# A change to a kernel

A Trainium2 kernel in Tile for eight cores. Each change is traced through the code before it is run; then its result is given, and at the end why.

## The inputs

From the reference program:

~~~python
kernel_name = 'mk_prb_d2_jaxref_r8_b97779'
~~~

The reference program's inputs, by name, type and shape, before any split over the cores:

~~~text
L0_attn_x: bfloat16 [2, 1024, 256]
L0_attn_Wq: bfloat16 [256, 256]
L0_attn_Wk: bfloat16 [256, 256]
L0_attn_Wv: bfloat16 [256, 256]
L0_attn_Wp: bfloat16 [256, 256]
L0_attn_bp: bfloat16 [256]
L0_ffn_W_fc: bfloat16 [1024, 256]
L0_ffn_W_proj: bfloat16 [256, 1024]
L1_attn_wq_a: bfloat16 [192, 256]
L1_attn_q_a_ln_w: bfloat16 [192]
L1_attn_wq_b: bfloat16 [3072, 192]
L1_attn_wkv_a: bfloat16 [128, 256]
L1_attn_kv_a_ln_w: bfloat16 [64]
L1_attn_wkv_b: bfloat16 [4096, 64]
L1_attn_wo: bfloat16 [256, 2048]
L1_ffn_w1: bfloat16 [704, 256]
L1_ffn_w2: bfloat16 [704, 256]
L1_ffn_w3: bfloat16 [256, 704]
~~~

## The kernel

This version passes the check below.

~~~python
import numpy as np
import ml_dtypes
import concourse.bass as bass
from concourse import mybir, masks
CORES = ("core_a", "core_b", "hbm")
G = [list(range(8))]
L0_SHIFT = 50.0
L1_SHIFT = 0.0
SUM_LO, SUM_HI = 1e-31, 1e35
MASKED = -3e38
QK_SCALE = 192.0 ** -0.5
F32_EPS = 1.1920929e-07
def input_shard_spec():
    return {
        "L0_attn_x": (None, CORES, None),
        "L0_attn_Wp": (None, None),
        "L0_ffn_W_fc": (CORES, None),
        "L0_ffn_W_proj": (None, CORES),
        "L1_attn_wq_a": (CORES, None),
        "L1_attn_wkv_a": (CORES, None),
        "L1_attn_wq_b": (CORES, None),
        "L1_attn_wkv_b": (CORES, None),
        "L1_attn_wo": (None, CORES),
        "L1_ffn_w1": (CORES, None),
        "L1_ffn_w2": (CORES, None),
        "L1_ffn_w3": (CORES, None),
    }
def rope_tables():
    inv = 1.0 / 10000.0 ** (np.arange(0, 64, 2, dtype=np.float32) / 64)
    f = np.arange(1024, dtype=np.float32)[:, None] * inv[None, :]
    emb = np.concatenate([f, f], axis=-1)
    return np.cos(emb), np.sin(emb)
def core_table():
    cos, sin = rope_tables()
    tab = np.zeros((8, 128, 658), np.float32)
    ji = np.arange(128)
    for r in range(8):
        pos = 128 * (ji // 16) + 16 * r + ji % 16
        tab[r, :, 0:128] = np.tile(cos[pos].T, (2, 1))
        tab[r, :, 128:256] = np.tile(sin[pos].T, (2, 1))
        tab[r, :, 256:320] = cos[pos]
        s = sin[pos].copy()
        s[:, :32] *= -1.0
        tab[r, :, 320:384] = s
        key = np.arange(128)
        tab[r, :, 384:400] = ((16 * r + np.arange(16))[None, :] >= key[:, None])
        tab[r, :, 400] = 128 * (ji // 16) + 16 * r
        tab[r, :, 401] = ji % 16
        tab[r, :, 402:530] = (key[None, :] >= key[:, None])
        tab[r, :, 530:658] = np.eye(128)
    return tab.astype(ml_dtypes.bfloat16)
def perm_table():
    m = np.zeros((64, 128), np.float32)
    for d in range(32):
        m[2 * d, d] = 1.0
        m[2 * d + 1, 32 + d] = 1.0
        m[2 * d + 1, 64 + d] = -1.0
        m[2 * d, 96 + d] = 1.0
    return m.astype(ml_dtypes.bfloat16)
def kernel(tc, ins, outs):
    nc = tc.nc
    dt = mybir.dt.bfloat16
    f32 = mybir.dt.float32
    A = mybir.ActivationFunctionType
    ALU = mybir.AluOpType
    AX = mybir.AxisListType
    out = outs[0]
    V, S, P, T = nc.vector, nc.scalar, nc.gpsimd, nc.tensor
    tab_d = nc.inline_tensor(core_table(), name="core_tab")
    perm_d = nc.inline_tensor(perm_table(), name="perm_tab")
    iota_d = nc.inline_tensor(np.arange(1024, dtype=np.float32), name="iota_tab")
    row_d = nc.inline_tensor((np.arange(128)[:, None] + 128 * np.arange(8)[None, :]).astype(np.float32), name="row_tab")
    with tc.sbuf_pool(name="sb", bufs=1) as sb, tc.sbuf_pool(name="wk", bufs=2) as wk, \
            tc.sbuf_pool(name="pt", bufs=6) as pt, \
            tc.psum_pool(name="psS", bufs=2) as psS, tc.psum_pool(name="psA", bufs=2) as psA, \
            tc.psum_pool(name="psG", bufs=2) as psG, tc.manual_schedule():
        made = {}
        def tile(shape, name, dtype=dt):
            if name not in made:
                made[name] = sb.tile(shape, dtype, name=name)
            return made[name]
        def gps(shape, dtype=f32):
            return psG.tile(shape, dtype, name="g")
        def bcast(dst, src, pattern, kind="repeat", **kw):
            with tc.collective(replica_groups=G, shared_outs=[dst], sems=1) as cc:
                inc = cc.remote_dma_broadcast_einops(dst, src, remote_sem=cc.sems[0], **{kind: pattern}, **kw)
                cc.wait_inc(cc.sems[0], inc, acquire=[dst])
        def load(eng, shape, name, src):
            t = tile(shape, name)
            eng.dma_start(out=t[:], in_=src)
            return t
        wqkv = tile([128, 3, 2, 256], "wqkv")
        def load_w(eng, i, n):
            eng.dma_start(out=wqkv[:, i], in_=ins["L0_attn_" + n].rearrange("(c p) e -> p c e", p=128))
        wqb = ins["L1_attn_wq_b"].rearrange("(h d) r -> d h r", d=192)
        x_own = load(nc.sync, [128, 2, 256], "x_own", ins["L0_attn_x"].rearrange("b p e -> p b e"))
        ident = load(S, [128, 128], "ident", tab_d[0, :, 530:658])
        load_w(S, 0, "Wk")
        load_w(nc.sync, 1, "Wq")
        load_w(nc.sync, 2, "Wv")
        wfp = tile([128, 512], "wfp")
        nc.sync.dma_start(out=wfp[:, 0:256], in_=ins["L0_ffn_W_fc"][:, :])
        nc.sync.dma_start(out=wfp[:, 256:512].rearrange("p (c e) -> p c e", c=2), in_=ins["L0_ffn_W_proj"].rearrange("(c p) e -> p c e", p=128))
        wo = load(nc.sync, [128, 2, 256], "wo", ins["L1_attn_wo"].rearrange("(c p) e -> p c e", p=128))
        wkvb = load(nc.sync, [128, 2, 2, 64], "wkvb", ins["L1_attn_wkv_b"].rearrange("(h k d) c -> d h k c", h=2, d=128))
        wqbn = load(nc.sync, [128, 2, 192], "wqbn", wqb[0:128])
        wqbp = load(nc.sync, [64, 2, 192], "wqbp", wqb[128:192])
        perm = load(nc.sync, [64, 128], "perm", perm_d[:, :])
        qw = load(nc.sync, [96, 2], "qw", ins["L1_attn_q_a_ln_w"].rearrange("(c p) -> p c", p=96))
        wqkva = tile([40, 256], "wqkva")
        nc.sync.dma_start(out=wqkva[0:16], in_=ins["L1_attn_wkv_a"][:, :])
        nc.sync.dma_start(out=wqkva[16:40], in_=ins["L1_attn_wq_a"][:, :])
        tri = load(nc.sync, [128, 128], "tri", tab_d[0, :, 402:530])
        w12 = tile([88, 2, 256], "w12")
        nc.sync.dma_start(out=w12[:, 0], in_=ins["L1_ffn_w1"][:, :])
        nc.sync.dma_start(out=w12[:, 1], in_=ins["L1_ffn_w2"][:, :])
        w3 = load(nc.sync, [32, 704], "w3", ins["L1_ffn_w3"][:, :])
        wp = load(nc.sync, [128, 2, 256], "wp", ins["L0_attn_Wp"].rearrange("(c p) e -> p c e", p=128))
        bp = load(nc.sync, [128, 256], "bp", ins["L0_attn_bp"][:].partition_broadcast(128))
        kvw = load(nc.sync, [128, 64], "kvw", ins["L1_attn_kv_a_ln_w"][:].partition_broadcast(128))
        pid = nc.sync.partition_id()
        tab = load(nc.sync, [128, 402], "tab", tab_d[bass.ds(pid, 1), :, 0:402].rearrange("o p f -> (o p) f"))
        negh = tile([128, 4], "negh", f32)
        P.memset(negh[:], -0.5)
        hot = tile([128, 512], "hot")
        V.memset(hot[:], 0.0)
        ones = tile([128, 128], "ones")
        V.memset(ones[:], 1.0)
        heater = [psA.tile([128, 512], f32, name="acc")]
        quiet = []
        def heat(n, spare=None):
            for _ in range(0 if quiet else n):
                T.matmul(heater[0][:] if spare is None else spare[:, 0], hot[:, 0:128], hot[:], start=True, stop=True)
        heat(5)
        shift0 = tile([128, 1], "shift0", f32)
        V.memset(shift0[:], -L0_SHIFT)
        sh1 = tile([128, 1], "sh1", f32)
        V.memset(sh1[:], -L1_SHIFT)
        warm = tile([128, 1], "warm", f32)
        S.activation(warm[:], shift0[:], A.Exp)
        vtk = tile([128, 2, 16, 32], "vtk")
        Vt = tile([128, 8, 4, 32], "Vt")
        packD = tile([128, 1024], "packD")
        packC = tile([128, 192], "packC")
        def rsqrt(out_, in_):
            P.tensor_tensor(out_, in_, negh[0:in_.shape[0], 0:in_.shape[1]], ALU.pow)
        def ln_stats(x, nm):
            st = tile([128, 2, 6], nm + "st", f32)
            mv = tile([128, 2, 2], nm + "mv", f32)
            rs = tile([128, 2], nm + "rs", f32)
            for b in range(2):
                V.bn_stats(st[:, b], x[:, b])
            for b in range(2):
                V.bn_aggr(mv[:, b], st[:, b])
            V.tensor_scalar(rs[:], mv[:, :, 1], 1e-5, None, ALU.add)
            rsqrt(rs[:], rs[:])
            return mv, rs
        def ln_apply(x, y, mv, rs):
            for b in range(2):
                V.tensor_scalar(y[:, b], x[:, b], mv[:, b, 0:1], rs[:, b:b + 1], ALU.subtract, ALU.mult)
        def layernorm(x, y, nm):
            ln_apply(x, y, *ln_stats(x, nm))
        def transpose2(y, yT):
            ps = gps([128, 2, 256], dt)
            for kc in range(2):
                for b in range(2):
                    T.transpose(ps[:, kc, 128 * b:128 * b + 128], y[:, b, 128 * kc:128 * kc + 128], ident[:])
            V.tensor_copy(yT[:], ps[:])
        xm = tile([128, 2, 256], "xm")
        bcast(xm[:].rearrange("p b e -> p (b e)"), x_own[:].rearrange("p b e -> p (b e)"), "R (S i) f -> S (R i) f", "rearrange")
        wq = tile([128, 512], "wq")
        packA = tile([128, 512], "packA")
        allA = tile([128, 8, 512], "allA")
        gsum = tile([128, 4], "gsum", f32)
        gall = tile([128, 8, 4], "gall", f32)
        packB = tile([128, 80], "packB")
        allB = tile([128, 8, 2, 40], "allB")
        allD = tile([128, 8, 1024], "allD")
        allC1 = tile([128, 4, 8, 88], "allC1")
        allC2 = tile([128, 8, 6, 32], "allC2")
        wpT = tile([128, 2, 256], "wpT")
        woT = tile([128, 2, 256], "woT")
        xnm = tile([128, 2, 256], "xnm")
        xnmT = tile([128, 2, 256], "xnmT")
        h2 = tile([128, 8, 256], "h2")
        x1 = tile([128, 2, 256], "x1", f32)
        x1b = tile([128, 2, 256], "x1b", f32)
        def ternary(w, n, q, nm):
            sc = tile([128, n], nm + "sc", f32)
            scb = tile([128, n], nm + "scb")
            th = tile([128, 2, n], nm + "th")
            g = tile([128, 3, 64 * n], nm + "g")
            wv = w.rearrange("p (n k) -> p n k", k=64)
            b3 = [128, n, 64]
            gv = g[:].rearrange("p t (n k) -> p t n k", k=64)
            V.tensor_reduce(sc[:], wv, axis=AX.X, op=ALU.add, apply_absolute_value=True)
            V.tensor_scalar(scb[:], sc[:], 1.0 / 64, None, ALU.mult)
            V.tensor_scalar(scb[:], scb[:], 1e-8, None, ALU.max)
            V.tensor_scalar(th[:, 0], scb[:], 0.5, None, ALU.mult)
            V.tensor_scalar(th[:, 1], scb[:], -0.5, None, ALU.mult)
            V.tensor_tensor(gv[:, 0], wv, th[:, 0].unsqueeze(2).to_broadcast(b3), ALU.is_gt)
            V.tensor_tensor(gv[:, 1], wv, th[:, 1].unsqueeze(2).to_broadcast(b3), ALU.is_lt)
            V.tensor_tensor(gv[:, 2], gv[:, 0], gv[:, 1], ALU.subtract)
            V.tensor_tensor(q.rearrange("p (n k) -> p n k", k=64), gv[:, 2], scb[:].unsqueeze(2).to_broadcast(b3), ALU.mult)
        def transposed(dst, blocks, eng):
            ps = gps([128, 2, 256], dt)
            for kc in range(2):
                for o in range(2):
                    T.transpose(ps[:, kc, 128 * o:128 * o + 128], blocks(kc, o), ident[:])
            if eng is S:
                S.activation(dst, ps[:], A.Copy)
            else:
                V.tensor_copy(dst, ps[:])
        xT0 = tile([128, 2, 256], "xT0")
        transposed(xT0[:], lambda kc, o: x_own[:, o, 128 * kc:128 * kc + 128], V)
        mv0, rs0 = ln_stats(x_own, "ln0")
        heat(1)
        wT = tile([128, 2, 3, 256], "wT")
        def weightT(i):
            transposed(wT[:, :, i], lambda kc, o: wqkv[:, i, o, 128 * kc:128 * kc + 128], S)
        P.memset(vtk[:], 1.0)
        P.memset(packD[:, 256:1024], 0.0)
        P.memset(packC[:], 0.0)
        kvo = tile([128, 8, 2, 65], "kvo")
        P.memset(kvo[:, :, :, 64:65], 1.0)
        okc = tile([128, 2], "okc", f32)
        onecol = tile([128, 1], "onecol", f32)
        V.memset(onecol[:], 1.0)
        def count_safe(col, sums, tmp):
            V.tensor_scalar(tmp, sums, SUM_LO, None, ALU.is_ge)
            V.scalar_tensor_tensor(tmp, sums, SUM_HI, tmp, ALU.is_le, ALU.mult, accum_out=okc[:, col:col + 1])
        weightT(0)
        weightT(1)
        pkq = psS.tile([128, 2, 512], f32, name="S")
        pcs = psS.tile([128, 2, 512], f32, name="S")
        cs = tile([128, 3, 256], "cs")
        for kc in range(2):
            T.matmul(pcs[:, 0], ones[:], wT[:, kc, 0:2], start=(kc == 0), stop=(kc == 1))
        S.activation(cs[:, 0:2], pcs[:, 0].rearrange("p (k o) -> p k o", k=2), A.Copy)
        for b in range(2):
            for kc in range(2):
                T.matmul(pkq[:, b], xT0[:, kc, 128 * b:128 * b + 128], wT[:, kc, 0:2], start=(kc == 0), stop=(kc == 1))
        weightT(2)
        nmr = tile([128, 2], "nmr", f32)
        V.scalar_tensor_tensor(nmr[:], mv0[:, :, 0], -1.0, rs0[:], ALU.mult, ALU.mult)
        tb = tile([128, 2, 3, 256], "tb")
        kf = tile([128, 2, 16, 16], "kf", f32)
        ktk = tile([128, 2, 16, 32], "ktk")
        qtk = tile([128, 2, 16, 32], "qtk")
        def j16(ap):
            return ap.rearrange("p (j d) -> p j d", d=16)
        def centred(dst, src, b, i):
            V.scalar_tensor_tensor(dst, j16(src), rs0[:, b:b + 1], j16(tb[:, b, i]), ALU.mult, ALU.add)
        for b in range(2):
            V.tensor_scalar(tb[:, b, 0:2], cs[:, 0:2], nmr[:, b:b + 1], None, ALU.mult)
            centred(kf[:, b], pkq[:, b, 0:256], b, 0)
            S.activation(ktk[:, b, :, 0:16], kf[:, b], A.Copy)
            P.tensor_tensor(ktk[:, b, :, 16:32], kf[:, b], ktk[:, b, :, 0:16], ALU.subtract)
            centred(qtk[:, b, :, 0:16], pkq[:, b, 256:512], b, 1)
            S.activation(qtk[:, b, :, 16:32], qtk[:, b, :, 0:16], A.Copy)
        pv = psA.tile([128, 2, 256], f32, name="acc")
        pcv = gps([128, 256])
        for kc in range(2):
            T.matmul(pcv[:], ones[:], wT[:, kc, 2], start=(kc == 0), stop=(kc == 1))
        S.activation(cs[:, 2], pcv[:], A.Copy)
        for b in range(2):
            for kc in range(2):
                T.matmul(pv[:, b], xT0[:, kc, 128 * b:128 * b + 128], wT[:, kc, 2], start=(kc == 0), stop=(kc == 1))
        QT = tile([128, 1024], "QT")
        KT = tile([128, 1024], "KT")
        VT = tile([128, 1024], "VT")
        def heads(src, dst, j0, j1, copy, wide=False):
            ps = psS.tile([128, 2, 16, 64], dt, name="S")[:, 0] if wide else gps([128, 16, 64], dt)[:]
            for b in range(2):
                for j in range(j0, j1):
                    for hh in range(2):
                        h = 2 * b + hh
                        T.transpose(ps[32 * h:32 * h + 32, j - j0], src[64 * hh:64 * hh + 64, b, j, :],
                                    ident[64 * hh:64 * hh + 64, 64 * hh:64 * hh + 64])
            copy(dst[:].rearrange("p (t j) -> p j t", j=16)[:, j0:j1], ps[:, 0:j1 - j0])
        qwf = tile([96, 2], "qwf", f32)
        P.tensor_copy(qwf[:], qw[:])
        def prep_out():
            transposed(woT[:], lambda hd, oc: wo[:, oc, 128 * hd:128 * hd + 128], S)
            ps = gps([128, 2, 40], dt)
            for k in range(2):
                T.transpose(ps[:, k], wqkva[:, 128 * k:128 * k + 128], ident[0:40, 0:40])
            S.activation(packB[:], ps[:].rearrange("p k m -> p (k m)"), A.Copy)
        def prep_q(ck):
            ps = gps([96, 384])
            for hd in range(2):
                T.matmul(ps[:, 64 - 64 * hd:128 - 64 * hd], wqbn[:, hd, 96 * ck:96 * ck + 96], wkvb[:, hd, 0, :], start=True, stop=True)
            for hd in range(2):
                T.matmul(ps[:, 128:384].rearrange("p (k h c) -> p k h c", k=2, h=2)[:, :, hd, :],
                         wqbp[:, hd, 96 * ck:96 * ck + 96], perm[:].rearrange("p (k c) -> p k c", k=2), start=True, stop=True)
            S.activation(packD[0:96, 256 + 384 * ck:256 + 384 * ck + 384], ps[:], A.Copy, scale=qwf[:, ck:ck + 1])
        ln1 = ln_stats(xm, "ln1")
        prep_out()
        heads(qtk, QT, 0, 16, S.copy, True)
        heads(ktk, KT, 0, 8, V.tensor_copy, True)
        ln_apply(xm, xnm, *ln1)
        heads(ktk, KT, 8, 16, V.tensor_copy)
        for ck in range(2):
            prep_q(ck)
        transpose2(xnm, xnmT)
        def bg_vtk(b):
            V.tensor_scalar(tb[:, b, 2], cs[:, 2], nmr[:, b:b + 1], None, ALU.mult)
            centred(vtk[:, b, :, 0:16], pv[:, b], b, 2)
        def bg_VT():
            heads(vtk, VT, 0, 16, V.tensor_copy)
        def bg_Vt():
            for half in range(2):
                ps = gps([128, 4, 128], dt)
                for k in range(4):
                    T.transpose(ps[:, k], VT[:, 512 * half + 128 * k:512 * half + 128 * k + 128], ident[:])
                V.tensor_copy(Vt[:, 4 * half:4 * half + 4].rearrange("p k h d -> p k (h d)"), ps[:])
        def bg_packA():
            ps = gps([128, 4, 128], dt)
            for k in range(2):
                T.transpose(ps[:, k], wq[:, 128 * k:128 * k + 128], ident[:])
                T.transpose(ps[:, 2 + k], wq[:, 256 + 128 * k:384 + 128 * k], ident[:])
            V.tensor_copy(packA[:], ps[:].rearrange("p a b -> p (a b)"))
        def bg_wcomb():
            ps = gps([128, 256])
            for hd in range(2):
                T.matmul(ps[64 * hd:64 * hd + 64, :], wkvb[:, hd, 1, :], woT[:, hd, :], start=True, stop=True)
            S.activation(packD[:, 0:256], ps[:], A.Copy)
        gather = tc.collective(replica_groups=G, shared_outs=[allB[:], allA[:], allD[:], gall[:]], sems=4)
        cc = gather.__enter__()
        def share(k, dst, src):
            inc = cc.remote_dma_broadcast_einops(dst, src, remote_sem=cc.sems[k], repeat="R p f -> S p R f")
            cc.wait_inc(cc.sems[k], inc, acquire=[dst])
        w12q = tile([88, 2, 256], "w12q")
        w12g = tile([88, 2, 256], "w12g")
        w3q = tile([32, 704], "w3q")
        w3g = tile([32, 704], "w3g")
        packW = tile([128, 4, 88], "packW")
        gs1 = tile([128, 4], "gs1", f32)
        gth = tile([128, 2, 3], "gth", f32)
        ones32 = tile([128, 128], "ones32", f32)
        fr = tile([128, 2], "fr", f32)
        hold = {}
        def bg_gsum():
            V.memset(gsum[:], 0.0)
            V.memset(ones32[:], 1.0)
            V.tensor_reduce(gsum[0:88, 0:2], w12[:], axis=AX.X, op=ALU.add, apply_absolute_value=True)
            V.tensor_reduce(gsum[0:32, 2:3], w3[:], axis=AX.X, op=ALU.add, apply_absolute_value=True)
        def bg_share():
            share(2, allA[:], packA[:])
            share(0, allB[:].rearrange("p r k m -> p r (k m)"), packB[:])
            share(1, allD[:], packD[:])
        def bg_share2():
            share(3, gall[:], gsum[:])
            gather.__exit__(None, None, None)
        def bg_wpT():
            transposed(wpT[:], lambda kc, oc: wp[:, oc, 128 * kc:128 * kc + 128], V)
        def bg_gs1():
            V.tensor_reduce(gs1[:], gall[:].rearrange("p r k -> p k r"), axis=AX.X, op=ALU.add)
        def bg_gth():
            ps = gps([128, 4])
            T.matmul(ps[:], ones32[:], gs1[:], start=True, stop=True)
            V.tensor_scalar(gth[:, 0], ps[:, 0:3], 1.0 / (704 * 256), 1e-8, ALU.mult, ALU.add)
            V.tensor_scalar(gth[:, 1], gth[:, 0], -0.5, None, ALU.mult)
            V.tensor_scalar(gth[:, 0], gth[:, 0], 0.5, None, ALU.mult)
        def bg_w12():
            for i in range(2):
                V.tensor_scalar(w12g[:, i], w12[:, i], gth[0:88, 1, i:i + 1], None, ALU.is_lt)
                V.scalar_tensor_tensor(w12q[:, i], w12[:, i], gth[0:88, 0, i:i + 1], w12g[:, i], ALU.is_gt, ALU.subtract)
        def bg_w3():
            V.tensor_scalar(w3g[:], w3[:], gth[0:32, 1, 2:3], 0.5, ALU.is_lt, ALU.mult)
            V.tensor_scalar(w3q[:], w3[:], gth[0:32, 0, 2:3], 0.5, ALU.is_gt, ALU.mult)
            V.tensor_tensor(w3q[:], w3q[:], w3g[:], ALU.subtract)
        def bg_packW():
            ps = gps([128, 352], dt)
            for i in range(2):
                for kc in range(2):
                    T.transpose(ps[:, 176 * i + 88 * kc:176 * i + 88 * kc + 88], w12q[:, i, 128 * kc:128 * kc + 128], ident[0:88, 0:88])
            V.tensor_copy(packW[:].rearrange("p k m -> p (k m)"), ps[:])
        def bg_packC():
            ps = gps([128, 192], dt)
            for k in range(6):
                n = 128 if k < 5 else 64
                T.transpose(ps[0:n, 32 * k:32 * k + 32], w3q[:, 128 * k:128 * k + n], ident[0:32, 0:32])
            V.tensor_copy(packC[:, 0:160], ps[:, 0:160])
            V.tensor_copy(packC[0:64, 160:192], ps[0:64, 160:192])
        def bg_shareC():
            with tc.collective(replica_groups=G, shared_outs=[allC1[:], allC2[:]], sems=1) as cc:
                inc = 0
                for k in range(4):
                    inc += cc.remote_dma_broadcast_einops(allC1[:, k], packW[:, k], remote_sem=cc.sems[0], repeat="R p f -> S p R f")
                inc += cc.remote_dma_broadcast_einops(allC2[:].rearrange("p r k m -> p r (k m)"), packC[:], remote_sem=cc.sems[0], repeat="R p f -> S p R f")
                cc.wait_inc(cc.sems[0], inc, acquire=[allC1[:], allC2[:]])
        def bg_hid(r2):
            ps = gps([128, 2, 256])
            for u in range(2):
                r = 2 * r2 + u
                for kc in range(2):
                    T.matmul(ps[:, u], allA[:, r, 128 * kc:128 * kc + 128], xnmT[:, kc, :], start=(kc == 0), stop=(kc == 1))
            sl = slice(2 * r2, 2 * r2 + 2)
            hr = wk.tile([128, 2, 256], dt, name="hr")
            V.tensor_scalar(hr[:], ps[:], 0.0, None, ALU.max)
            V.tensor_tensor(h2[:, sl], hr[:], hr[:], ALU.mult)
        def bg_gram():
            ps = gps([128, 2, 128])
            for b in range(2):
                for r in range(8):
                    hb = h2[:, r, 128 * b:128 * b + 128]
                    T.matmul(ps[:, b], hb, hb, start=(r == 0), stop=(r == 7))
            gj = tile([128, 128], "gj", f32)
            for b in range(2):
                V.scalar_tensor_tensor(gj[:], ps[:, b], 1.0 / 1024, ident[:], ALU.mult, ALU.mult, accum_out=fr[:, b:b + 1])
            V.tensor_scalar(fr[:], fr[:], F32_EPS, None, ALU.add)
            rsqrt(fr[:], fr[:])
        def bg_proj(b):
            if b == 0:
                hold["proj"] = gps([128, 2, 256])
            ps = hold["proj"]
            for r in range(8):
                T.matmul(ps[:, b], h2[:, r, 128 * b:128 * b + 128], allA[:, r, 256:512], start=(r == 0), stop=(r == 7))
        xb = tile([128, 2, 256], "xb", f32)
        def bg_bias():
            P.tensor_tensor(xb[:], xm[:], bp[:].unsqueeze(1).to_broadcast([128, 2, 256]), ALU.add)
        def bg_x1():
            for b in range(2):
                V.scalar_tensor_tensor(x1b[:, b], hold["proj"][:, b], fr[:, b:b + 1], xb[:, b], ALU.mult, ALU.add)
        ctxS = tile([128, 8, 128], "ctxS")
        steps = [(c, kb) for c in range(2) for kb in range(4 * c + 4)]
        accs = {}
        ptiles = {}
        def scores0(s):
            c, kb = steps[s]
            o = max(0, 128 * kb - 512 * c)
            n = 512 - o
            p = pt.tile([128, 4, 512], dt, name="p")
            ptiles[s] = p
            for hp in range(2):
                st = psS.tile([128, 2, 512], f32, name="S")
                for u in range(2):
                    h = 2 * hp + u
                    T.matmul(st[:, u, 0:n], KT[32 * h:32 * h + 32, 128 * kb:128 * kb + 128],
                             QT[32 * h:32 * h + 32, 512 * c + o:512 * c + 512], start=True, stop=True)
                S.activation(p[:, 2 * hp:2 * hp + 2, 0:n], st[:, :, 0:n], A.Exp, bias=shift0[:], scale=0.25)
                if s == 11:
                    V.tensor_tensor(p[:, 2 * hp:2 * hp + 2, 0:128], p[:, 2 * hp:2 * hp + 2, 0:128],
                                    tri[:].unsqueeze(1).to_broadcast([128, 2, 128]), ALU.mult)
                elif kb >= 4 * c:
                    P.affine_select(p[:, 2 * hp:2 * hp + 2, 0:128], p[:, 2 * hp:2 * hp + 2, 0:128], pattern=[[0, 2], [1, 128]],
                                    compare_op=ALU.is_ge, fill=0.0, base=0, channel_multiplier=-1)
        def values0(s):
            c, kb = steps[s]
            o = max(0, 128 * kb - 512 * c)
            n = 512 - o
            if kb == 0:
                accs[c] = psA.tile([128, 512], f32, name="acc")
            acc = accs[c]
            p = ptiles.pop(s)
            for h in range(4):
                T.matmul(acc[32 * h:32 * h + 32, o:512], Vt[:, kb, h, :], p[:, h, 0:n],
                         start=(kb == 0), stop=(kb == 4 * c + 3))
            if kb == 4 * c + 3:
                (S.copy if c else V.tensor_copy)(ctxS[:, :, 64 * c:64 * c + 64].rearrange("p s (j i) -> p j s i", i=16),
                                                 acc[:].rearrange("p (j s i) -> p j s i", j=4, s=8))
        S_, V_ = scores0, values0
        S_(0)
        bg_wcomb()
        ternary(wfp[:], 8, wq[:], "t")
        S_(1)
        bg_vtk(0)
        bg_packA()
        bg_share()
        bg_vtk(1)
        S_(2)
        S_(3)
        bg_VT()
        S_(4)
        bg_Vt()
        S_(5)
        V_(0)
        V_(1)
        bg_hid(0)
        S_(6)
        V_(2)
        V_(3)
        bg_hid(1)
        S_(7)
        V_(4)
        bg_hid(2)
        V_(5)
        bg_gsum()
        bg_share2()
        S_(8)
        bg_hid(3)
        V_(6)
        S_(9)
        V_(7)
        bg_gram()
        S_(10)
        bg_proj(0)
        V_(8)
        S_(11)
        bg_proj(1)
        bg_gs1()
        bg_bias()
        V_(9)
        bg_wpT()
        V_(10)
        V_(11)
        bg_x1()
        heat(6)
        def exact_rows(lhsT, rhs, pos, scale, values):
            st = psS.tile([128, 2, 512], f32, name="S")
            for u in range(2):
                T.matmul(st[:, u], lhsT, rhs[u], start=True, stop=True)
            xs = pt.tile([128, 2, 512], f32, name="p")
            xpq = pt.tile([128, 2, 8, 128], dt, name="p")
            xp, xpT = xpq[:, 0], xpq[:, 1]
            mx = tile([128, 1], "mx", f32)
            V.tensor_scalar(xs[:], tile([128, 2, 512], "iota", f32)[:], pos, MASKED, ALU.is_gt, ALU.mult)
            V.tensor_tensor(xs[:], st[:], xs[:], ALU.add)
            V.tensor_reduce(mx[:], xs[:].rearrange("p u k -> p (u k)"), axis=AX.X, op=ALU.max)
            V.tensor_scalar(mx[:], mx[:], -scale, None, ALU.mult)
            S.activation(xp.rearrange("p j k -> p (j k)"), xs[:].rearrange("p u k -> p (u k)"), A.Exp, bias=mx[:], scale=scale)
            ps = gps([128, 8, 128], dt)
            for j in range(8):
                T.transpose(ps[:, j], xp[:, j], ident[:])
            V.tensor_copy(xpT, ps[:])
            ps = gps([128, values[0].shape[-1]])
            for j in range(8):
                T.matmul(ps[:], xpT[:, j], values[j], start=(j == 0), stop=(j == 7))
            return ps
        def exact0():
            nc.sync.dma_start(out=tile([128, 2, 512], "iota", f32)[:].rearrange("p u k -> p (u k)"), in_=iota_d[:].partition_broadcast(128))
            rows = load_f32(row_d)
            xo = tile([128, 4, 32], "xo")
            xr = tile([128, 1], "xr", f32)
            for qb in range(8):
                for h in range(4):
                    hs = slice(32 * h, 32 * h + 32)
                    ps = exact_rows(QT[hs, 128 * qb:128 * qb + 128], [KT[hs, 512 * u:512 * u + 512] for u in range(2)],
                                    rows[:, qb:qb + 1], 0.25, [Vt[:, j, h, :] for j in range(8)])
                    V.reciprocal(xr[:], ps[:, 16:17])
                    V.tensor_scalar(xo[:, h], ps[:], xr[:], None, ALU.mult)
                ps = gps([128, 128], dt)
                T.transpose(ps[:], xo[:].rearrange("p h d -> p (h d)"), ident[:])
                V.tensor_copy(ctxS[:, :, 16 * qb:16 * qb + 16], ps[:].rearrange("p (s i) -> p s i", i=16))
        def load_f32(src):
            t = tile([128, 8], "rows", f32)
            nc.sync.dma_start(out=t[:], in_=src[:, :])
            return t
        p1 = []
        def after_attention(exact):
            ctxR = tile([128, 8, 128], "ctxR")
            if not exact:
                heater[0] = psA.tile([128, 512], f32, name="acc")
            bcast(ctxR[:], ctxS[:], "R p S f -> S p R f", "rearrange")
            if not exact:
                bg_gth()
                bg_w12()
                bg_packW()
                bg_w3()
                bg_packC()
            if not exact:
                for k in range(4):
                    pp = pt.tile([128, 2, 8, 128], dt, name="p")
                    for u in range(2):
                        j = 2 * k + u
                        if j:
                            P.memset(pp[:, u, :, 0:16 * j], 0.0)
                        p1.append(pp[:, u])
            ctx = tile([128, 2, 8, 2, 16], "ctx")
            rc = tile([128, 8, 4], "rc", f32)
            ps = gps([128, 8, 4, 32], dt)
            for k in range(8):
                T.transpose(ps[:, k].rearrange("p h d -> p (h d)"), ctxR[:, k], ident[:])
            sums0 = ps[:, :, :, 16]
            V.reciprocal(rc[:], sums0)
            for b in range(2):
                V.tensor_tensor(ctx[:, b], ps[:, :, 2 * b:2 * b + 2, 0:16],
                                rc[:, :, 2 * b:2 * b + 2].unsqueeze(3).to_broadcast([128, 8, 2, 16]), ALU.mult)
            if not exact:
                count_safe(0, sums0, tile([128, 8, 4], "oks", f32)[:])
            heat(3)
            ctxT = tile([128, 2, 2, 128], "ctxT")
            for b in range(2):
                ps = gps([128, 2, 128], dt)
                for kc in range(2):
                    T.transpose(ps[:, kc], ctx[:, b, 4 * kc:4 * kc + 4].rearrange("p r h d -> p (r h d)"), ident[:])
                (V.tensor_copy if b == 0 else S.copy)(ctxT[:, b], ps[:])
            xc = tile([128, 2, 256], "xc")
            st1 = tile([128, 2, 6], "st1", f32)
            mv1 = tile([128, 2, 2], "mv1", f32)
            v1 = tile([128, 2], "v1", f32)
            rs1 = tile([128, 2], "rs1", f32)
            xcT = tile([128, 2, 256], "xcT")
            for b in range(2):
                ps = gps([128, 256])
                for kc in range(2):
                    T.matmul(ps[:], ctxT[:, b, kc], wpT[:, kc, :], start=(kc == 0), stop=(kc == 1))
                V.tensor_tensor(x1[:, b], ps[:], x1b[:, b], ALU.add)
                V.bn_stats(st1[:, b], x1[:, b])
                V.bn_aggr(mv1[:, b], st1[:, b])
                V.tensor_scalar(xc[:, b], x1[:, b], mv1[:, b, 0:1], None, ALU.subtract)
            heat(7)
            V.tensor_scalar(v1[:], mv1[:, :, 1], 1e-5, None, ALU.add)
            rsqrt(rs1[:], v1[:])
            ps = gps([128, 2, 256], dt)
            for b in range(2):
                for kc in range(2):
                    T.transpose(ps[:, kc, 128 * b:128 * b + 128], xc[:, b, 128 * kc:128 * kc + 128], ident[:])
            heat(2)
            V.tensor_copy(xcT[:], ps[:])
            lat = [psA.tile([128, 512], f32, name="acc"), gps([128, 512])]
            for lo, hi, o0 in ((0, 16, 0), (16, 40, 128)):
                for b in range(2):
                    for kc in range(2):
                        T.matmul(lat[b][:, o0:o0 + 8 * (hi - lo)], xcT[:, kc, 128 * b:128 * b + 128], allB[:, :, kc, lo:hi],
                                 start=(kc == 0), stop=(kc == 1))
            heat(8)
            ktok = tile([128, 2, 128], "ktok")
            qn = tile([128, 2, 192], "qn")
            ss = tile([128, 4], "ss", f32)
            rr = tile([128, 4], "rr", f32)
            junk = tile([128, 192], "junk")
            tr = tile([128, 2, 128], "tr")
            for b in range(2):
                V.tensor_scalar(tr[:, b], tab[:, 256:384], rs1[:, b:b + 1], None, ALU.mult)
            S.activation(junk[:, 0:64], lat[0][:, 0:64], A.Square, scale=0.125, accum_out=ss[:, 0:1])
            S.activation(junk[:], lat[0][:, 128:320], A.Square, scale=192.0 ** -0.5, accum_out=ss[:, 2:3])
            qst = tile([128, 2, 6], "qst", f32)
            qmv = tile([128, 2, 2], "qmv", f32)
            V.bn_stats(qst[:, 0], lat[1][:, 0:64])
            V.bn_stats(qst[:, 1], lat[1][:, 128:320])
            V.bn_aggr(qmv[:, 0], qst[:, 0])
            V.bn_aggr(qmv[:, 1], qst[:, 1])
            ssv = ss[:].rearrange("p (k b) -> p k b", k=2)[:, :, 1]
            V.tensor_tensor(ssv, qmv[:, :, 0], qmv[:, :, 0], ALU.mult)
            V.tensor_tensor(ssv, ssv, qmv[:, :, 1], ALU.add)
            V.scalar_tensor_tensor(rr[:].rearrange("p (k b) -> p k b", k=2), v1[:].unsqueeze(1).to_broadcast([128, 2, 2]), 1e-6,
                                   ss[:].rearrange("p (k b) -> p k b", k=2), ALU.mult, ALU.add)
            rsqrt(rr[:], rr[:])
            ka = tile([128, 2, 64], "ka")
            kb_ = tile([128, 2, 64], "kb_")
            for b in (1, 0):
                kp = lat[b][:, 64:128].rearrange("p (n t) -> p t n", t=2)
                V.tensor_tensor(ka[:, b].rearrange("p (t n) -> p t n", t=2), kp, tr[:, b, 0:64].rearrange("p (t n) -> p t n", t=2), ALU.mult)
                for t in range(2):
                    V.tensor_tensor(kb_[:, b, 32 * t:32 * t + 32], kp[:, 1 - t], tr[:, b, 64 + 32 * t:96 + 32 * t], ALU.mult)
            V.tensor_tensor(ktok[:, :, 0:64], ka[:], kb_[:], ALU.add)
            for b in (1, 0):
                V.scalar_tensor_tensor(ktok[:, b, 64:128], lat[b][:, 0:64], rr[:, b:b + 1], kvw[:], ALU.mult, ALU.mult)
            kTl = tile([128, 2, 128], "kTl")
            ps = gps([128, 2, 128], dt)
            for b in range(2):
                T.transpose(ps[:, b], ktok[:, b], ident[:])
            V.tensor_copy(kTl[:], ps[:])
            kvl = tile([128, 2, 64], "kvl")
            V.tensor_copy(kvl[:], ktok[:, :, 64:128])
            for b in range(2):
                S.activation(qn[:, b], lat[b][:, 128:320], A.Copy, scale=rr[:, 2 + b:3 + b])
            kTg = tile([128, 8, 2, 128], "kTg")
            kvg = tile([128, 8, 2, 64], "kvg")
            with tc.collective(replica_groups=G, shared_outs=[kTg[:], kvg[:]], sems=2) as cc:
                inc = cc.remote_dma_broadcast_einops(kTg[:].rearrange("p r b t -> p r (b t)"), kTl[:].rearrange("p b t -> p (b t)"),
                                                     remote_sem=cc.sems[0], repeat="R p f -> S p R f")
                cc.wait_inc(cc.sems[0], inc, acquire=[kTg[:]])
                inc = cc.remote_dma_broadcast_einops(kvg[:].rearrange("p j b c -> p j (b c)"), kvl[:].rearrange("p b c -> p (b c)"),
                                                     remote_sem=cc.sems[1], repeat="R (j i) f -> S (R i) j f", sizes={"i": 16})
                cc.wait_inc(cc.sems[1], inc, acquire=[kvg[:]])
            if not exact:
                bg_shareC()
            qlT = tile([96, 2, 256], "qlT")
            ps = gps([96, 2, 256], dt)
            for b in range(2):
                for ck in range(2):
                    T.transpose(ps[:, ck, 128 * b:128 * b + 128], qn[:, b, 96 * ck:96 * ck + 96], ident[:])
            V.tensor_copy(qlT[:, 0], ps[:, 0])
            S.activation(qlT[:, 1], ps[:, 1], A.Copy)
            heat(2)
            kTA = tile([128, 2, 8, 128], "kTA")
            kTB = tile([128, 2, 8, 128], "kTB")
            def key_blocks(b):
                src = kTg[:, :, b, :].rearrange("p r (j i) -> p j r i", i=16)
                S.copy(kTB[0:64, b].rearrange("p j (r i) -> p j r i", i=16), src[64:128])
                V.tensor_copy(kTA[:, b].rearrange("p j (r i) -> p j r i", i=16), src)
                V.tensor_copy(kTB[64:128, b], kTA[0:64, b])
                P.tensor_copy(kvo[:, :, b, 0:64], kvg[:, :, b, :])
            qT = tile([128, 2, 2, 8, 128], "qT")
            cossin = tab[:, 0:256].rearrange("p (k t) -> p k t", k=2).unsqueeze(2).to_broadcast([128, 2, 2, 128])
            wqv = allD[0:96, :, 256:1024].rearrange("p r (k m) -> p r k m", k=2)
            def queries(b, c, early=False):
                if early:
                    st = psS.tile([128, 2, 512], f32, name="S")
                    psp = st[:, 0].rearrange("p (k u t) -> p k u t", k=2, u=2)
                    psa = gps([128, 2, 128])[:]
                else:
                    psp = gps([128, 2, 2, 128])[:]
                    psa = gps([128, 2, 128])[:]
                Rs = slice(2 * c, 2 * c + 2)
                for k in range(3):
                    for u in range(2):
                        for ck in range(2):
                            T.matmul(psp[:, k, u] if k < 2 else psa[:, u], wqv[:, 2 * c + u, ck, (128 + 128 * k) % 384:(128 + 128 * k) % 384 + 128],
                                     qlT[:, ck, 128 * b:128 * b + 128], start=(ck == 0), stop=(ck == 1))
                if early:
                    yield
                c12 = wk.tile([128, 2, 2, 128], dt, name="c12")
                V.tensor_tensor(c12[:], psp, cossin, ALU.mult)
                S.activation(qT[0:64, 1, b, Rs, :], psa[0:64], A.Copy)
                S.activation(qT[64:128, 0, b, Rs, :], psa[64:128], A.Copy)
                V.tensor_tensor(qT[0:64, 0, b, Rs, :], c12[0:64, 0], c12[0:64, 1], ALU.add)
                V.tensor_tensor(qT[64:128, 1, b, Rs, :], c12[64:128, 0], c12[64:128, 1], ALU.add)
                yield
            hid = tile([128, 6, 256], "hid")
            def ffn_chunk(k):
                n = 128 if k < 5 else 64
                ps = gps([128, 2, 256])
                for i in range(2):
                    for kc in range(2):
                        T.matmul(ps[0:n, i], allC1[:, 2 * i + kc].rearrange("p r m -> p (r m)")[:, 128 * k:128 * k + n], xlT[:, kc, :],
                                 start=(kc == 0), stop=(kc == 1))
                th = wk.tile([128, 256], f32, name="th")
                S.activation(th[0:n], ps[0:n, 0], A.Tanh, scale=0.5)
                V.scalar_tensor_tensor(hid[0:n, k], th[0:n], 1.0, ps[0:n, 1], ALU.add, ALU.mult)
            def ffn_out(b):
                ps = gps([128, 256])
                for k in range(6):
                    n = 128 if k < 5 else 64
                    T.matmul(ps[:], hid[0:n, k, 128 * b:128 * b + 128], allC2[0:n, :, k, :], start=(k == 0), stop=(k == 5))
                add_out(b, ps)
            xT = tile([128, 8, 2, 128], "xT")
            sums1 = tile([128, 4, 2, 4], "sums1", f32)
            ob = tile([128, 2, 256], "ob")
            bad = tile([1, 1], "bad", f32)
            bads = tile([1, 8, 1], "bads", f32)
            anybad = tile([1, 1], "anybad", mybir.dt.int32)
            og = tile([128, 2, 8, 256], "og")
            of = out.rearrange("b (j p) e -> p j b e", p=128)
            parts = [0, 0]
            def add_out(b, ps):
                parts[b] += 1
                if parts[b] < 3:
                    V.tensor_tensor(x1[:, b], ps[:], x1[:, b], ALU.add)
                else:
                    V.tensor_tensor(ob[:, b], ps[:], x1[:, b], ALU.add)
                    with tc.collective(replica_groups=G, shared_outs=[og[:, b], bads[:]], sems=3) as cc:
                        if b == 1 and not exact:
                            inc = cc.remote_dma_broadcast_einops(bads[:], bad[:], remote_sem=cc.sems[2], repeat="R p f -> S p R f")
                            cc.wait_inc(cc.sems[2], inc, acquire=[bads[:]])
                        for k in range(2):
                            half = og[:, b, 4 * k:4 * k + 4]
                            inc = cc.remote_dma_broadcast_einops(half, ob[64 * k:64 * k + 64, b], remote_sem=cc.sems[k],
                                                                 repeat="R (j i) f -> S (R i) j f", sizes={"i": 16})
                            cc.wait_inc(cc.sems[k], inc, acquire=[half])
                    for k in range(2):
                        nc.sync.dma_start(out=of[:, 4 * k:4 * k + 4, b, :], in_=og[:, b, 4 * k:4 * k + 4])
            def attn_out(b, q4):
                ps = gps([128, 256])
                for R in range(4 * q4, 4 * q4 + 4):
                    T.matmul(ps[:], xT[:, R, b, :], allD[:, R, 0:256], start=(R == 4 * q4), stop=(R == 4 * q4 + 3))
                add_out(b, ps)
            def run(g):
                for _ in g:
                    pass
            first = [queries(0, c, True) for c in range(2)]
            for g in first:
                next(g)
            key_blocks(0)
            for g in first:
                run(g)
            xl = tile([128, 2, 256], "xl")
            xlT = tile([128, 2, 256], "xlT")
            def bg_xl():
                for b in range(2):
                    V.tensor_scalar(xl[:, b], xc[:, b], rs1[:, b:b + 1], None, ALU.mult)
            work = {
                2: [lambda: run(queries(0, 2)), bg_xl], 4: [lambda: run(queries(0, 3))], 5: [lambda: transpose2(xl, xlT)], 6: [lambda: ffn_chunk(0)],
                10: [lambda: run(queries(1, 0))], 12: [lambda: run(queries(1, 1))], 13: [lambda: key_blocks(1)], 14: [lambda: ffn_chunk(1)],
                15: [lambda: ffn_chunk(2)], 18: [lambda: run(queries(1, 2))], 20: [lambda: run(queries(1, 3))], 21: [lambda: ffn_chunk(3)],
                22: [lambda: ffn_chunk(4)], 23: [lambda: ffn_chunk(5)], 27: [lambda: ffn_out(0)], 28: [lambda: ffn_out(1)],
            }
            m16 = tab[:, 384:400].unsqueeze(1).to_broadcast([128, 8, 16])
            def normalise(b, q4, aa):
                last = b == 1 and q4 == 1
                rc1 = wk.tile([128, 2, 4], f32, name="rc1")
                xn = wk.tile([128, 4, 2, 64], dt, name="xn")
                for u in range(2):
                    V.reciprocal(rc1[:, u], aa[u][:, :, 64])
                    if last and u == 1:
                        for k in range(4):
                            S.activation(xn[:, k, u, :], aa[u][:, k, 0:64], A.Copy, scale=rc1[:, u, k:k + 1])
                    else:
                        V.tensor_tensor(xn[:, :, u, :], aa[u][:, :, 0:64], rc1[:, u].unsqueeze(2).to_broadcast([128, 4, 64]), ALU.mult)
                    V.tensor_copy(sums1[:, 2 * b + q4, u], aa[u][:, :, 64])
                if last:
                    count_safe(1, sums1[:], tile([128, 4, 2, 4], "okt", f32)[:])
                    okn = tile([128, 1], "okn", f32)
                    V.tensor_tensor(okn[:], okc[:, 0:1], okc[:, 1:2], ALU.add)
                    heat(4, psS.tile([128, 2, 512], f32, name="S"))
                yield
                if last:
                    pst = [gps([128, 2, 128], dt) for _ in range(2)]
                    for k in range(4):
                        T.transpose(pst[k // 2][:, k % 2], xn[:, k].rearrange("p u c -> p (u c)"), ident[:])
                    pn = psS.tile([128, 2, 512], f32, name="S")
                    T.matmul(pn[0:1, 0, 0:1], okn[:], onecol[:], start=True, stop=True)
                    V.tensor_copy(xT[:, 4 * q4:4 * q4 + 2, b, :], pst[0][:])
                    S.copy(xT[:, 4 * q4 + 2:4 * q4 + 4, b, :], pst[1][:])
                    V.tensor_scalar(bad[:], pn[0:1, 0, 0:1], 128.0 * 64 - 0.5, None, ALU.is_lt)
                    heat(2, psS.tile([128, 2, 512], f32, name="S"))
                else:
                    ps = gps([128, 4, 128], dt)
                    for k in range(4):
                        T.transpose(ps[:, k], xn[:, k].rearrange("p u c -> p (u c)"), ident[:])
                    V.tensor_copy(xT[:, 4 * q4:4 * q4 + 4, b, :], ps[:])
                yield
                attn_out(b, q4)
                yield
            steps1 = [(b, q4, j) for b in range(2) for q4 in range(2) for j in (0, 7, 1, 6, 2, 5, 3, 4)]
            acc1 = {}
            pend = []
            def scores1(s):
                b, q4, j = steps1[s]
                n = 128 - 16 * j
                st = psS.tile([128, 2, 512], f32, name="S")
                sv = st[:, :, 0:4 * n].rearrange("p u (h q) -> p u h q", q=n)
                for u, kk in enumerate((kTA, kTB)):
                    T.matmul(sv[:, u], kk[:, b, j, :], qT[:, u, b, 4 * q4:4 * q4 + 4, 16 * j:128], start=True, stop=True)
                p = p1[j]
                S.activation(p[:, :, 16 * j:128].rearrange("p (u h) q -> p u h q", u=2), sv, A.Exp, bias=sh1[:], scale=QK_SCALE)
                V.tensor_tensor(p[:, :, 16 * j:16 * j + 16], p[:, :, 16 * j:16 * j + 16], m16, ALU.mult)
            def values1(s):
                b, q4, j = steps1[s]
                if j == 0:
                    acc1[b, q4] = (psA.tile([128, 4, 65], f32, name="acc"), psA.tile([128, 4, 65], f32, name="acc"))
                aa = acc1[b, q4]
                p = p1[j]
                for h in range(8):
                    T.matmul(aa[h // 4][:, h % 4], p[:, h], kvo[:, j, b, :], start=(j == 0 and h % 4 == 0), stop=(j == 4 and h % 4 == 3))
                if j == 4:
                    g = normalise(b, q4, aa)
                    next(g)
                    pend.append(g)
            if exact:
                for s in sorted(work):
                    for f in work[s]:
                        f()
                own = tile([128, 1], "own", f32)
                V.tensor_tensor(own[:], tab[:, 400:401], tab[:, 401:402], ALU.add)
                xo = tile([128, 2, 64], "xo1")
                xr = tile([128, 1], "xr", f32)
                for b in range(2):
                    for R in range(8):
                        for u, kk in enumerate((kTA, kTB)):
                            ps = exact_rows(qT[:, u, b, R, :], [kk[:, b, 4 * v:4 * v + 4, :] for v in range(2)], own[:], QK_SCALE,
                                            [kvo[:, j, b, :] for j in range(8)])
                            V.reciprocal(xr[:], ps[:, 64:65])
                            V.tensor_scalar(xo[:, u], ps[:, 0:64], xr[:], None, ALU.mult)
                        ps = gps([128, 128], dt)
                        T.transpose(ps[:], xo[:].rearrange("p u c -> p (u c)"), ident[:])
                        V.tensor_copy(xT[:, R, b, :], ps[:])
                    attn_out(b, 0)
                    attn_out(b, 1)
                return
            for s in range(35):
                if s >= 3:
                    values1(s - 3)
                if s < 32:
                    scores1(s)
                if pend and s % 8 != 2 and next(pend[0], 1):
                    pend.pop(0)
                for f in work.get(s, ()):
                    f()
            for g in pend:
                for _ in g:
                    pass
            V.tensor_reduce(anybad[:], bads[:].rearrange("p r k -> p (r k)"), axis=AX.X, op=ALU.max)
            return anybad
        flag = nc.values_load(after_attention(False)[0:1, 0:1], min_val=0, max_val=1)
        with tc.If(flag > 0):
            quiet.append(1)
            exact0()
            after_attention(True)
~~~

## The check

Each version is built for the chip and then run in the instruction-level simulator with its race detector on. The run must end, and the outputs must be finite and agree with the reference within bounds. A version can fail by a data race, a semaphore race, a deadlock, NaN or inf, wrong values, a read of memory that it has not written, or a refusal by the build. The simulator fills memory that was never written with NaN and refuses most reads of bytes that still belong to an earlier tile. Tile gives a tile its slot at its first write; tiles of one tag take their slots in the order in which the code first writes them, while other ready work may be reordered; a deadlock over slots is found when the kernel is built.

## Change 1, to the kernel above

~~~diff
--- before.py
+++ after.py
@@ -298,16 +298,14 @@
         prep_out()
         heads(qtk, QT, 0, 16, S.copy, True)
         heads(ktk, KT, 0, 8, V.tensor_copy, True)
-        ln_apply(xm, xnm, *ln1)
         heads(ktk, KT, 8, 16, V.tensor_copy)
-        for ck in range(2):
-            prep_q(ck)
-        transpose2(xnm, xnmT)
+        prep_q(0)
         def bg_vtk(b):
             V.tensor_scalar(tb[:, b, 2], cs[:, 2], nmr[:, b:b + 1], None, ALU.mult)
             centred(vtk[:, b, :, 0:16], pv[:, b], b, 2)
         def bg_VT():
-            heads(vtk, VT, 0, 16, V.tensor_copy)
+            heads(vtk, VT, 0, 8, S.copy)
+            heads(vtk, VT, 8, 16, V.tensor_copy)
         def bg_Vt():
             for half in range(2):
                 ps = gps([128, 4, 128], dt)
@@ -462,17 +460,25 @@
                                                  acc[:].rearrange("p (j s i) -> p j s i", j=4, s=8))
         S_, V_ = scores0, values0
         S_(0)
+        heat(2)
+        ln_apply(xm, xnm, *ln1)
+        transpose2(xnm, xnmT)
+        ternary(wfp[:], 8, wq[:], "t")
+        heat(3)
+        S_(1)
+        prep_q(1)
         bg_wcomb()
-        ternary(wfp[:], 8, wq[:], "t")
-        S_(1)
+        heat(4)
         bg_vtk(0)
         bg_packA()
         bg_share()
         bg_vtk(1)
         S_(2)
+        heat(1)
         S_(3)
         bg_VT()
         S_(4)
+        heat(1)
         bg_Vt()
         S_(5)
         V_(0)
@@ -554,12 +560,6 @@
                 heater[0] = psA.tile([128, 512], f32, name="acc")
             bcast(ctxR[:], ctxS[:], "R p S f -> S p R f", "rearrange")
             if not exact:
-                bg_gth()
-                bg_w12()
-                bg_packW()
-                bg_w3()
-                bg_packC()
-            if not exact:
                 for k in range(4):
                     pp = pt.tile([128, 2, 8, 128], dt, name="p")
                     for u in range(2):
@@ -666,8 +666,6 @@
                 inc = cc.remote_dma_broadcast_einops(kvg[:].rearrange("p j b c -> p j (b c)"), kvl[:].rearrange("p b c -> p (b c)"),
                                                      remote_sem=cc.sems[1], repeat="R (j i) f -> S (R i) j f", sizes={"i": 16})
                 cc.wait_inc(cc.sems[1], inc, acquire=[kvg[:]])
-            if not exact:
-                bg_shareC()
             qlT = tile([96, 2, 256], "qlT")
             ps = gps([96, 2, 256], dt)
             for b in range(2):
@@ -773,11 +771,15 @@
                 for b in range(2):
                     V.tensor_scalar(xl[:, b], xc[:, b], rs1[:, b:b + 1], None, ALU.mult)
             work = {
-                2: [lambda: run(queries(0, 2)), bg_xl], 4: [lambda: run(queries(0, 3))], 5: [lambda: transpose2(xl, xlT)], 6: [lambda: ffn_chunk(0)],
-                10: [lambda: run(queries(1, 0))], 12: [lambda: run(queries(1, 1))], 13: [lambda: key_blocks(1)], 14: [lambda: ffn_chunk(1)],
-                15: [lambda: ffn_chunk(2)], 18: [lambda: run(queries(1, 2))], 20: [lambda: run(queries(1, 3))], 21: [lambda: ffn_chunk(3)],
-                22: [lambda: ffn_chunk(4)], 23: [lambda: ffn_chunk(5)], 27: [lambda: ffn_out(0)], 28: [lambda: ffn_out(1)],
+                2: [lambda: run(queries(0, 2)), bg_xl], 4: [lambda: run(queries(0, 3))], 5: [lambda: transpose2(xl, xlT)],
+                9: [lambda: run(queries(1, 0))], 11: [lambda: run(queries(1, 1))], 12: [lambda: key_blocks(1)],
+                13: [lambda: run(queries(1, 2))], 15: [lambda: run(queries(1, 3))],
+                17: [lambda: ffn_chunk(0)], 18: [lambda: ffn_chunk(1)], 20: [lambda: ffn_chunk(2)],
+                21: [lambda: ffn_chunk(3)], 22: [lambda: ffn_chunk(4)], 23: [lambda: ffn_chunk(5)], 25: [lambda: ffn_out(0)], 28: [lambda: ffn_out(1)],
             }
+            if not exact:
+                for s, f in ((1, bg_gth), (1, bg_w12), (3, bg_packW), (5, bg_w3), (7, bg_packC), (7, bg_shareC)):
+                    work.setdefault(s, []).append(f)
             m16 = tab[:, 384:400].unsqueeze(1).to_broadcast([128, 8, 16])
             def normalise(b, q4, aa):
                 last = b == 1 and q4 == 1
~~~

### Trace

1. Hunks in order.
- Hunk 1: `ln_apply(xm, xnm, ...)`, `transpose2(xnm, xnmT)` and the `ck = 1` trip of `prep_q` leave the prologue. `bg_VT` becomes two `heads` calls of eight j each, using `S.copy` and `V.tensor_copy`, on tag `g` in place of one call.
- Hunk 2: in the attention-0 list, `heat(2)`, `ln_apply`, `transpose2`, `heat(3)`, `prep_q(1)`, `heat(4)` and two `heat(1)` appear. `ternary` still precedes `S_(1)`, and `bg_wcomb` now follows it.
- Hunks 3 and 4: the five weight steps leave the head of `after_attention(False)`, and `bg_shareC()` leaves its place after the key and value gather.
- Hunk 5: `work` gets a new timetable, and a loop adds `bg_gth`, `bg_w12`, `bg_packW`, `bg_w3`, `bg_packC` and `bg_shareC` at s = 1, 1, 3, 5, 7, 7 when `not exact`.

2. Is `xnmT` written before it is read? Its readers are the matmuls of `bg_hid(r2)`, first called after `V_(1)`. `transpose2(xnm, xnmT)` is now right after `S_(0)`, with `ln_apply` in front of it, and `ln1` is still computed in the prologue. `xm` came through the first `bcast`, closed by its `wait_inc`. Program order gives writer before reader, and Tile draws the dependency.

3. Is all of `packD` written before it is sent? `bg_share` sends `packD[:]` with `share(1, allD[:], packD[:])`. `P.memset(packD[:, 256:1024], 0.0)` comes first. `prep_q(0)` writes columns 256 to 639 on partitions 0:96, `prep_q(1)` columns 640 to 1023, and `bg_wcomb` columns 0 to 255 on all 128. In the new list the order is `S_(1)`, `prep_q(1)`, `bg_wcomb`, `heat(4)`, `bg_vtk(0)`, `bg_packA`, `bg_share`. All three writers precede the send. `bg_packA` reads `wq`, which `ternary` wrote before `S_(1)`. `packB` comes from `prep_out`, unmoved.

4. Does the split `bg_VT` cover `VT`? The first call has j from 0 to 7 in `ps[..., j - 0]`, copying `ps[:, 0:8]` to `dst[...][:, 0:8]`. The second has j = 8 giving index 0, j = 15 giving index 7, copied to `[:, 8:16]`. Sixteen j in all. The tile `gps([128, 16, 64], dt)` is 2048 bytes, one bank; its upper half is neither written nor read. Each transpose writes 64 two-byte elements at unit step, an even run on a 4-byte boundary, which is the shape the Trainium skill's PSUM page gives as landing correctly. The four outputs are on partitions `32*h`, one quadrant each. ScalarE and VectorE copies read two different `g` tiles, which lie in different banks while both are live. ScalarE reads PSUM and writes SBUF, which is legal. `bg_Vt` reads `VT` after `S_(4)`, later than both.

5. Do the new `heat` calls close a cycle over tag `acc`? Pool `psA` has bufs=2. First writes in order: `heater[0]` takes slot A, `pv` slot B, then `accs[0]`, then `accs[1]`. The heater tile is still written by `heat(6)` after `bg_x1`, so slot A stays held throughout. `pv` is last read by `bg_vtk(1)`, before `S_(2)`, so `accs[0]`, first written in `V_(0)`, takes B. `accs[1]` is first written in `V_(4)`, while `accs[0]` is last read by the `ctxS` copy at the end of `V_(3)`. The new calls, all before `S_(5)`, lie inside a lifetime that already reaches `heat(6)`, and demand no slot. The matmuls have `start=True` and nothing reads the bank, and `hot` was set to zero beforehand. No cycle.

6. Tag `g` in the attention-0 list, bufs=2. `transpose2`, `prep_q(1)`, `bg_wcomb`, `bg_packA`, the two `heads` and the two trips of `bg_Vt` each allocate, fill and evacuate within the same call. The one long-lived holder, `hold["proj"]`, starts at `bg_proj(0)` and keeps one slot until `bg_x1`; only `bg_wpT` comes between with one tile. The moved `bg_gth` is now far later still, so nothing more competes.

7. Do the delayed weight steps meet their inputs? `bg_gth` reads `gs1`, written by `bg_gs1` after `bg_share2` waited on sems[3] for `gall`; it still runs in the attention-0 list. `ones32` is set in `bg_gsum`. Within the loop: s = 1 writes `gth`, then `w12g` and `w12q`; s = 3 writes `packW`; s = 5 writes `w3q`, after `transpose2(xl, xlT)` in the same list; s = 7 writes `packC`, then sends. The pad of `packC`, partitions 64:128 of columns 160:192, was set by the early `P.memset(packC[:], 0.0)`. Key s = 5 exists, keys 1, 3, 7 are created by `setdefault`; the closures live in the enclosing scope.

8. Can `ffn_chunk` read `allC1` or `allC2` before they arrive? `bg_shareC` waits with `cc.wait_inc(cc.sems[0], inc, acquire=[allC1[:], allC2[:]])` on the sum of its five increments, a full-count wait. First reader `ffn_chunk(0)` is at s = 17, `ffn_out(0)` at s = 25. All are after s = 7. On the exact path the loop over `work` adds no share, yet the same `made` tiles keep the data of the first pass, and `xlT` is made anew at key 5, before key 17.

9. Are the queries and keys in time? `steps1` runs (0,0) at s = 0 to 7, (0,1) at 8 to 15, (1,0) at 16 to 23, (1,1) at 24 to 31. At s = 8 heads 4 to 7 are needed: `queries(0, 2)` at 2, `queries(0, 3)` at 4. At s = 16, batch 1, heads 0 to 3: keys 9 and 11, and `key_blocks(1)` at 12. At s = 24, heads 4 to 7: keys 13 and 15. `values1` for (1,0) begins at s = 19, and `kvo[:, :, 1]` was written at 12. `scores1(s)` precedes `work` in a trip, yet every producer is in an earlier trip.

10. Does the shifted `ffn_out(0)` disturb the count in `parts`? `normalise` starts when `values1` reaches j = 4: s = 10, 18, 26, 34. Trip 10 has 10 % 8 = 2, so no `next`. Transposes come at 11, `attn_out` at 12, the pop at 13. Likewise `attn_out(0, 1)` falls at s = 20. At s = 25 `ffn_out(0)` makes `parts[0]` equal 3: final write of `ob[:, 0]` and the send. For batch 1, `attn_out(1, 0)` runs at s = 28 ahead of `work`, `ffn_out(1)` gives 2, and the drain after the loop gives 3, after `bad` is written. `hid` is complete at s = 23.

11. Tag `g` inside the loop: at s = 11 the transposes of `normalise` take one tile and release it through the `xT` copy, then `queries(1, 1)` takes two and frees them before its end. At s = 12 `attn_out` takes one. At s = 20 and 28 `attn_out` and the ffn pieces each take one in turn. `normalise` for the last block takes two after the loop. No call needs a third while two are held. `acc` in the loop keeps the rhythm of `values1`; the second heater tile ends at `heat(2)` before `kTA`.

12. Do the collectives still pair up? `bg_shareC` opens its own `with` at s = 7, after the key and value gather closed and before the batch 0 send at s = 25. Every core traces the same order, and its semaphore is waited for once. The internals of `tc.collective` are left out, so the ready handshake of `allC1` cannot be checked; the printed wait precedes every read. `DMA` transposes are absent, so the remote-write hazard of the Trainium skill's hang page has nothing to act on.

13. Weighing: no place led to a failure. The riskiest new access is the read of `allC1` by `ffn_chunk(0)` at s = 17, closed by the `wait_inc` with `acquire=[allC1[:], allC2[:]]` at s = 7. Next is the long-held heater slot, closed by `pv` freeing the other one before `V_(0)`. The arithmetic on each value is unaltered. The forecast is that the version will pass.

Verdict before the run: it passes the check (chance of passing: 88 in 100).

### Result

The version passed the check.

## Why change 1 passed

A near version read memory that it had not written, or went out of bounds:

~~~text
concourse.bass_interp.WorkerFailure: Worker process crashed during simulation: 3 (exit code 1), 4 (exit code 1), 7 (exit code 1)
Worker 3 raised RuntimeError: Attempt to read data for sbuf tensor packD_177 (id: 32) accessed memory that's partially uninitialized
(The other workers' errors are in this exception's `raised`, and on stderr.)
~~~

From that version to this one:

~~~diff
--- before.py
+++ after.py
@@ -468,4 +468,5 @@
         S_(1)
         prep_q(1)
+        bg_wcomb()
         heat(4)
         bg_vtk(0)
@@ -474,5 +475,4 @@
         bg_vtk(1)
         S_(2)
-        bg_wcomb()
         heat(1)
         S_(3)
~~~

The easiest break is `share(1, allD[:], packD[:])` in `bg_share()`, which reads the whole of `packD`. Columns 256 to 1023 are safe early, through `P.memset(packD[:, 256:1024], 0.0)` and the two `prep_q` trips. Columns 0 to 255 have a single writer: `S.activation(packD[:, 0:256], ps[:], A.Copy)` in `bg_wcomb`. The line that keeps the version right is therefore `bg_wcomb()` before `heat(4)`, ahead of `bg_share()`.

The near version has that call only after `bg_vtk(1)` and `S_(2)`, so `bg_share()` comes first in the traced code. A read gets a dependency only on a writer already traced, so the send took 256 columns that nothing had written. Its message agrees: `Attempt to read data for sbuf tensor packD_177` that is `partially uninitialized`, on worker 3. The two hunks do nothing but move that call.

The rule comes from the code's order and the check's statement that unwritten memory is refused. A receiver's count on `cc.sems[1]` could not help, since it orders reads of `allD`, not the sender's source. What a chip would send from those bytes was not run; `attn_out` would use them through `allD[:, R, 0:256]`.

The rest holds too: `bg_shareC` is traced at s = 7, before `ffn_chunk(0)` at 17.

The trace in hindsight. Step 3 decided it: it listed the memset and the three later writers of `packD`, with columns 256 to 639, 640 to 1023 and 0 to 255, and placed all before the send. The recount agrees.

Step 7 is false in "after `bg_share2` waited on sems[3]": `cc.wait_inc` executes nothing there; it makes this core's later read of `gall`, in `bg_gs1`, wait for the count. The conclusion stands. Step 8's "`bg_shareC` waits" and step 12's "its semaphore is waited for once" err in the same way: `cc.wait_inc` itself holds nothing at s = 7, and the later reads of `allC1` and `allC2`, in `ffn_chunk` and `ffn_out`, wait for the sum of the five increments. Step 9's "heads 4 to 7" are values of the index R, each of which carries two heads (u = 0 and 1); its trips are unaffected.

Step 13 ranked the `allC1` read as riskiest; the near run shows that the `packD` send was the tighter place. Step 12 left the collective's internals open; the pass settles that doubt for the simulator only. The trips recounted in steps 9 and 10 agree with the code.

To carry over. When a call that fills part of a packed send buffer moves among background steps, list every column range's writer and check that each stands before the broadcast that reads the whole buffer.
